# Double-buffering the routed token rows and their slot indices, with the expert scatter spread over two attention trips

A Trainium2 kernel in raw Bass, reviewed for correctness before it was run.

## The reference

~~~python
import numpy as np
import jax
import jax.numpy as jnp
def _softmax(x, axis=-1):
    return jax.nn.softmax(x, axis=axis)
def _gelu(x):
    return jax.nn.gelu(x, approximate=True)
def _silu(x):
    return jax.nn.silu(x)
def _sigmoid(x):
    return jax.nn.sigmoid(x)
def _layernorm(x, axis=-1, eps=1e-05):
    m = jnp.mean(x, axis=axis, keepdims=True)
    v = jnp.var(x, axis=axis, keepdims=True)
    return (x - m) / jnp.sqrt(v + eps)
def _scatter_add(tgt, idx, src, axis=0):
    return tgt.at[idx].add(src)
def _segment_sum(src, seg, n):
    return jax.ops.segment_sum(src, seg, n)
kernel_name = 'mk_adj_ffn_d1_adj_r2_06478b'
def setup_inputs(seed: int=0):
    np.random.seed(seed)
    _w = jnp.asarray
    def _rec_inputs():
        import jax
        import jax.numpy as jnp
        _gk = jax.random.key(seed)
        x = -0.0002928 + 1 * jax.random.normal(jax.random.fold_in(_gk, 1), (16, 512, 256), jnp.float32)
        _a = jax.random.bernoulli(jax.random.fold_in(_gk, 2), 0.03125, (16, 512, 512))
        _a = jnp.logical_or(_a, jnp.swapaxes(_a, -1, -2))
        _a = jnp.logical_or(_a, jnp.eye(512, dtype=bool))
        adj = _a.astype(jnp.int32)
        return (x, adj)
    x, adj = _rec_inputs()
    def _L0_gnn_setup():
        import jax, jax.numpy as jnp
        import numpy as np
        B, N, H, NH = (8, 512, 256, 8)
        DK = H // NH
        key = jax.random.key(seed)
        ks = jax.random.split(key, 6)
        x = jax.random.normal(ks[0], (B, N, H), dtype=jnp.float32)
        adj = jax.random.randint(ks[1], (B, N, N), 0, 2, dtype=jnp.int32)
        adj = jnp.maximum(adj, jnp.eye(N, dtype=jnp.int32)[None])
        s = 1.0 / np.sqrt(H)
        Wq = jax.random.normal(ks[2], (H, H), dtype=jnp.float32) * s
        Wk = jax.random.normal(ks[3], (H, H), dtype=jnp.float32) * s
        Wv = jax.random.normal(ks[4], (H, H), dtype=jnp.float32) * s
        Wg = jax.random.normal(ks[5], (H, 2 * H), dtype=jnp.float32) * (1.0 / np.sqrt(2 * H))
        bg = jnp.zeros((H,), dtype=jnp.float32)
        return {'x': x, 'adj': adj, 'Wq': Wq, 'Wk': Wk, 'Wv': Wv, 'Wg': Wg, 'bg': bg}
    _L0_gnn_all = _L0_gnn_setup()
    _L0_gnn_in = {k: v for k, v in _L0_gnn_all.items() if k in ('Wq', 'Wk', 'Wv', 'Wg', 'bg')}
    del _L0_gnn_all
    def _L0_ffn_setup():
        import jax, jax.numpy as jnp
        import numpy as np
        B, T, H = (2, 1024, 256)
        E, K, INTER = (8, 2, 512)
        key = jax.random.key(seed)
        ks = jax.random.split(key, 8)
        s_h = 1.0 / np.sqrt(H)
        s_i = 1.0 / np.sqrt(INTER)
        return {'x': jax.random.normal(ks[0], (B, T, H), dtype=jnp.float32), 'router_w': jax.random.normal(ks[1], (H, E), dtype=jnp.float32) * s_h, 'Wg': jax.random.normal(ks[2], (E, H, INTER), dtype=jnp.float32) * s_h, 'Wu': jax.random.normal(ks[3], (E, H, INTER), dtype=jnp.float32) * s_h, 'Wd': jax.random.normal(ks[4], (E, INTER, H), dtype=jnp.float32) * s_i, 'Sg': jax.random.normal(ks[5], (H, INTER), dtype=jnp.float32) * s_h, 'Su': jax.random.normal(ks[6], (H, INTER), dtype=jnp.float32) * s_h, 'Sd': jax.random.normal(ks[7], (INTER, H), dtype=jnp.float32) * s_i}
    _L0_ffn_all = _L0_ffn_setup()
    _L0_ffn_in = {k: v for k, v in _L0_ffn_all.items() if k in ('router_w', 'Wg', 'Wu', 'Wd', 'Sg', 'Su', 'Sd')}
    del _L0_ffn_all
    return {'x': x, 'adj': adj, 'L0_gnn_Wq': _L0_gnn_in['Wq'], 'L0_gnn_Wk': _L0_gnn_in['Wk'], 'L0_gnn_Wv': _L0_gnn_in['Wv'], 'L0_gnn_Wg': _L0_gnn_in['Wg'], 'L0_gnn_bg': _L0_gnn_in['bg'], 'L0_ffn_router_w': _L0_ffn_in['router_w'], 'L0_ffn_Wg': _L0_ffn_in['Wg'], 'L0_ffn_Wu': _L0_ffn_in['Wu'], 'L0_ffn_Wd': _L0_ffn_in['Wd'], 'L0_ffn_Sg': _L0_ffn_in['Sg'], 'L0_ffn_Su': _L0_ffn_in['Su'], 'L0_ffn_Sd': _L0_ffn_in['Sd']}
def reference(x, adj, L0_gnn_Wq, L0_gnn_Wk, L0_gnn_Wv, L0_gnn_Wg, L0_gnn_bg, L0_ffn_router_w, L0_ffn_Wg, L0_ffn_Wu, L0_ffn_Wd, L0_ffn_Sg, L0_ffn_Su, L0_ffn_Sd):
    import jax
    import jax.numpy as jnp
    def _L0_gnn_ref(x, adj, Wq, Wk, Wv, Wg, bg):
        import jax, jax.numpy as jnp
        import numpy as np
        B, N, H, NH = (8, 512, 256, 8)
        DK = H // NH
        b, n, h = x.shape
        q = (x @ Wq.T).reshape(b, n, NH, DK)
        k = (x @ Wk.T).reshape(b, n, NH, DK)
        v = (x @ Wv.T).reshape(b, n, NH, DK)
        scores = jnp.einsum('bqhd,bkhd->bhqk', q, k) / jnp.sqrt(jnp.float32(DK))
        mask = (adj != 0)[:, None, :, :]
        scores = jnp.where(mask, scores, -jnp.inf)
        attn = jax.nn.softmax(scores, axis=-1)
        c = jnp.einsum('bhqk,bkhd->bqhd', attn, v).reshape(b, n, h)
        gate = jax.nn.sigmoid(jnp.concatenate([c, x], axis=2) @ Wg.T + bg)
        return gate * x + (1.0 - gate) * c
    def _L0_ffn_ref(x, router_w, Wg, Wu, Wd, Sg, Su, Sd):
        import jax, jax.numpy as jnp
        import numpy as np
        B, T, H = (2, 1024, 256)
        E, K, INTER = (8, 2, 512)
        b, t, h = x.shape
        flat = x.reshape(b * t, h)
        n = flat.shape[0]
        full_scores = jax.nn.softmax(flat @ router_w, axis=-1)
        w, idx = jax.lax.top_k(full_scores, K)
        w = w / jnp.sum(w, axis=-1, keepdims=True)
        cw = jnp.zeros((n, E), dtype=flat.dtype).at[jnp.arange(n)[:, None], idx].add(w)
        g = jnp.einsum('nh,ehi->eni', flat, Wg)
        u = jnp.einsum('nh,ehi->eni', flat, Wu)
        y = jnp.einsum('eni,eih->enh', jax.nn.silu(g) * u, Wd)
        out = jnp.einsum('ne,enh->nh', cw, y)
        out = out + jax.nn.silu(flat @ Sg) * (flat @ Su) @ Sd
        return out.reshape(b, t, h)
    x = x + _L0_gnn_ref(_layernorm(x, axis=-1), adj, L0_gnn_Wq, L0_gnn_Wk, L0_gnn_Wv, L0_gnn_Wg, L0_gnn_bg)
    x = x + _L0_ffn_ref(_layernorm(x, axis=-1), L0_ffn_router_w, L0_ffn_Wg, L0_ffn_Wu, L0_ffn_Wd, L0_ffn_Sg, L0_ffn_Su, L0_ffn_Sd)
    return x
_drawn_inputs = setup_inputs
def setup_inputs(seed=0):
    import zlib
    import numpy as np
    out = dict(_drawn_inputs(seed))
    spreads = {'L0_gnn_bg': (0.0, 0.27)}
    factors = {}
    for name, (base, spread) in spreads.items():
        noise = np.random.default_rng([zlib.crc32(name.encode()), seed]).standard_normal(out[name].shape)
        drawn = base * np.exp(spread * noise) if base else spread * noise
        out[name] = jnp.asarray(drawn.astype(out[name].dtype))
    for name, factor in factors.items():
        out[name] = (out[name] * factor).astype(out[name].dtype)
    return out
~~~

## The kernel before

This version passed the check below.

Parts that the change does not touch are left out, as marked.

~~~python
from collections import namedtuple
from contextlib import ExitStack
import concourse.bass as bass
from concourse import mybir
P = 128
F32 = mybir.dt.float32
F32R = mybir.dt.float32r
BF16 = mybir.dt.bfloat16
I32 = mybir.dt.int32
U32 = mybir.dt.uint32
ALU = mybir.AluOpType
ACT = mybir.ActivationFunctionType
AX_X = mybir.AxisListType.X
LN_EPS = 1e-5
MASKED = -1e30
BLOCK = 512
XW = 256 + 4
UNIT_AT = {"L0": 0, "M0": 1, "Q1": 2, "K1": 4, "V0": 6, "V1": 8, "C0": 10, "C1": 11, "R0": 12, "Z0": 14, "Z1": 15, "Z2": 16,
           "Z3": 17, "P0": 18, "P1": 19, "Q0": 22, "K0": 24, "X0": 29, "X1": 30}
HALVES = "QKV"
ACT_AT = {"exp": 5}
DVE_AT = {"choose": 3, "mark": 4, "weigh": 6, "place": 14, "stat": 8, "var": 9, "bias0": 11, "bias1": 16, "gate": 19,
          "x1": 20, "stat2": 21, "var2": 23}
POOL_AT = {"diff": 8, "x1": 10, "rstd": 12, "xn": 13, "rstd2": 24, "xn2": 25}
SCATTER_AT = {17: [0, 1], 18: [2, 3], 19: [4], 20: [5], 21: [6], 22: [7]}
SEAM_BANKS = {"L0": 5, "M0": 5, "C0": 4, "C1": 5, "R0": 4, "Z0": 5, "Z1": 4, "Z2": 5, "Z3": 4, "X0": 5, "X1": 4}
LAST_BANKS = {"L0": 5, "M0": 4, "R0": 5}
SEAM_HEAD = 4
SHARED_AT = {21: 0, 24: 1, 27: 2}
FIRST_HIGH, FIRST_LOW = 24, 26
COUNT, SPLIT, TABLES, HALF_TABLES = 7, 8, 9, 10
Attention = namedtuple("Attention", "sync tensor scalar vector pool unit RT s_done t_free t_full pv s_rt g_full g_free "
                                    "s_st s_ref s_xnst")
Experts = namedtuple("Experts", "sync tensor scalar vector pool count")
def seam(nb, slots, count, slot, step, prepare=None):
    for b in range(-1, nb):
        for p in range(slots):
            slot(b, p)
            if prepare is not None and b == nb - 1:
                prepare(p)
    for p in range(SEAM_HEAD):
# ... lines 42 to 50 left out
def attention_phase(nc, sems, held, banks, x, adj, wqkv, wgate, bg, router_w, xn_dram, x1_dram, xt2_dram, xg_dram,
                    ident, msum, xn2, idx, s_scat, region):
    NB, N, D = x.shape
    NT = N // P
    NH = 8
    DK = D // NH
    KF = D // P
    HPT = P // DK
    SCALE = float(DK) ** -0.5
    E = router_w.shape[1]
    TURN = 3
    EXP = 1
    EVAC = 4
    PV = 12
    BACK = 21
    RING = 8
    GRP = 4
    TB_ = 2 * GRP
    HALF = 2 * P
    POS = NH * NT
    if True:
        def sb(name, shape, dt=F32):
            return held.enter_context(nc.sbuf_tensor(name, shape, dt))
        def sem(name):
            return sems.enter_context(nc.semaphore(name))
        S = banks[0:2]
        T = banks[2:4]
        C = banks[4]
        G = banks[5:8]
        QH, QL, KH, KL = range(4)
        SR = 3 * DK
# ... lines 82 to 184 left out
        RT_MAX = NT
        RT_IX = RT_MAX + NT
        RT_EF = RT_IX + 1
        RT_OH = RT_EF + 1
        RT_MB = RT_OH + 1
        RT_DL = RT_MB + 1
        RT_MSD = RT_DL + 1
        RT_EA = RT_MSD + 1
        RT_W0 = RT_EA + 1
        RT_W1 = RT_W0 + 3
        RT_MS = RT_W1 + 1
        RT_PICK = RT_MS + 1
        RT_SLOT = RT_PICK + 1
        RT_IDX = RT_SLOT + 1
        RT = RT_IDX
# ... lines 200 to 203 left out
        UNITS = {p: name for name, p in sorted(UNIT_AT.items(), key=lambda x: x[1])}
        ORDER = list(UNITS.values())
        NU = len(ORDER)
        HI = [u for u in ORDER if u[0] in "PQKC"]
        PIECES = {p: [] for p in range(POS)}
        END_AT = {}
# ... lines 210 to 214 left out
        DONE = {p: [u for u in ORDER if END_AT[u] == p] for p in range(POS)}
# ... lines 216 to 247 left out
        def sync(sp):
# ... lines 249 to 251 left out
            sp.dma_start(diff[:, 0:3, :].rearrange("p i d -> p (i d)").rearrange("p (k n) -> p k n", k=1),
                         wqkv[P:2 * P, :].rearrange("(k p) n -> p k n", p=P)).then_inc(s_w, 16)
            sp.dma_start(x1[:, :, :], wgate.rearrange("(k p) n -> p k n", p=P)).then_inc(s_w, 16)
            sp.dma_start(rw[:, :, :], router_w.rearrange("(k p) e -> p k e", p=P)).then_inc(s_w, 16)
            sp.dma_start(bgt[:, :], bg.rearrange("(o d) -> o d", o=1).to_broadcast([P, D])).then_inc(s_w, 16)
# ... lines 257 to 260 left out
            def begin(b):
                par, att, pre, post = flags(b)
                B = b + 1
                A = b - 1
# ... lines 265 to 270 left out
                if pre:
# ... lines 272 to 277 left out
                    sp.dma_start(adj_i[:, :, :], (adj_t[B] if isinstance(B, int) else
                                 adj_t[bass.ds(B, 1)].rearrange("o p i n -> p (o i) n"))[:, 0:2]).then_inc(s_adj, 16)
                if post:
                    sp.wait_ge(s_d, A * 2)
# ... lines 282 to 291 left out
            def end(b):
                par, att, pre, post = flags(b)
                B = b + 1
                A = b - 1
                if pre:
# ... lines 297 to 302 left out
                    sp.dma_start(adj_i[:, :, :], (adj_t[B] if isinstance(B, int) else
                                 adj_t[bass.ds(B, 1)].rearrange("o p i n -> p (o i) n"))[:, 2:4]).then_inc(s_adj, 16)
                if post:
                    dyn = not isinstance(A, int)
                    sp.wait_ge(s_mix, A * 2 + 2)
                    sp.dma_start(x1_t[bass.ds(A, 1)].rearrange("o p i d -> p (o i) d")
                                 if dyn else x1_t[A], x1[:, :, :]).then_inc(s_st, 16)
                if pre:
                    if att:
# ... lines 312 to 318 left out
        def tensor(pe):
            pe.wait_ge(s_const, 9)
            def split(out, lh, ll, rh, rl, first, last):
                pe.matmul(out, lh, rh, start=first, stop=False)
                pe.matmul(out, lh, rl, start=False, stop=False)
                return pe.matmul(out, ll, rh, start=False, stop=last)
            def turn(out, src, kf):
                for i in range(NT):
                    last = pe.transpose(out[:, P * i:P * i + P], src[:, i, P * kf:P * kf + P], ident[:, :])
                return last
            def do_unit(b, par, name, piece, end):
                B, A = b + 1, b - 1
# ... lines 331 to 333 left out
                if piece == 0 and not (isinstance(b, int) and b == -1 and ORDER.index(name) < 2):
                    pe.wait_ge(g_free, unit(b, name) - (1 if b >= NB else 2))
                if name[0] == "P":
                    pe.wait_ge(s_xn, B * NT + NT)
# ... lines 338 to 356 left out
                elif name[0] == "Z":
                    if isinstance(b, int) and b == 1:
                        pe.wait_ge(s_set, 7)
                    tok = slice(P * k, P * k + P)
                    pe.matmul(o[:, 0:D], pick2[:, :], bg2[:, :], start=True, stop=False)
                    for kf in range(KF):
                        split(o[:, 0:D], xt_h[s][:, kf, tok], xt_l[s][:, kf, tok],
                              wg_h[:, KF + kf, :], wg_l[:, KF + kf, :], False, False)
                    for kf in range(KF):
                        pe.wait_ge(g_free, unit(b, f"C{kf}") + 1)
                        last = split(o[:, 0:D], ct_h[:, kf, tok], ct_l[:, kf, tok],
                                     wg_h[:, kf, :], wg_l[:, kf, :], False, kf == KF - 1)
                elif name[0] == "X":
                    pe.wait_ge(s_xn2, A * NT + NT)
                    last = turn(o, xn2, k)
                elif name[0] == "L":
                    zt = z[:, :, :].rearrange("p i d -> p (i d)")
                    for kf in range(KF):
                        pe.wait_ge(g_free, unit(b - 1, f"X{kf}") + 1)
                        for i in range(NT):
                            last = pe.matmul(o[DK * i:DK * i + DK, 0:P], rw_wide[:, kf, :],
                                             zt[:, N * kf + P * i:N * kf + P * i + P], start=kf == 0, stop=kf == KF - 1)
                elif name[0] == "M":
                    pe.wait_ge(g_free, unit(b, "L0") + 1)
                    last = pe.transpose(o[:, 0:P], lgt[:, :], ident[:, :])
                elif name[0] == "R":
                    pe.wait_ge(s_rt, (b - 2) * RT + RT_MB)
                    for i in range(NT):
                        pe.matmul(o[:, E * i:E * i + E], below[:, :], mb[:, i, :], start=True, stop=False)
                        for j in range(i):
                            pe.matmul(o[:, E * i:E * i + E], ones_b[:, :], mb[:, j, :], start=False, stop=False)
                        last = pe.matmul(o[:, E * i:E * i + E], ones_b[:, :], msum[:, :], start=False, stop=True)
                if end:
                    last.then_inc(g_full, 1)
            def at(b, p):
                par, att, pre, post = flags(b)
                if att:
# ... lines 394 to 400 left out
                    pe.matmul(S[p % 2][:, :], stack[0:SR, hd, 0, P * tq:P * tq + P], stack[0:SR, hd, 1, :],
                              start=True, stop=True).then_inc(s_full, 1)
                eb, ep, was = behind(b, p, TURN, att)
                if was:
# ... lines 405 to 408 left out
                    for kt in range(NT):
                        last = pe.transpose(T[ep % 2][:, P * kt:P * kt + P],
                                            pf[ep % RING][:, P * kt:P * kt + P], ident[:, :])
                    last.then_inc(t_full, 1)
                for name, piece, end in PIECES[p]:
                    if has(b, name, att, pre, post):
# ... lines 415 to 419 left out
                if was and ep % TB_ == 0:
# ... lines 421 to 426 left out
                    for kt in range(NT):
                        for j in range(GRP):
                            last = pe.matmul(C[DK * j:DK * j + DK, HALF * r:HALF * r + HALF],
                                             v[:, kt, GRP * g + j, :], pt[r][:, j, kt, :],
                                             start=kt == 0, stop=kt == NT - 1)
                    last.then_inc(pv, 1)
                eb, ep, was = behind(b, p, BACK + 1, att)
                if was and ep % 16 == 0:
                    g = ep // 16
                    pe.wait_ge(s_ct, eb * 2 + g + 1)
                    for i in range(NT):
                        last = pe.transpose(C[:, P * i:P * i + P], ct[g][:, P * i:P * i + P], ident[:, :])
                    last.then_inc(b_full, 1)
            return at
        def scalar(act):
            zf = z[:, :, :].rearrange("p i d -> p (i d)")
            df = diff[:, :, :].rearrange("p i d -> p (i d)")
            def evacuate(b, par, name):
                B, A = b + 1, b - 1
# ... lines 446 to 472 left out
            def at(b, p):
                par, att, pre, post = flags(b)
                A = b - 1
# ... lines 476 to 479 left out
                if first(b) and p == UNIT_AT["P1"] + 2:
                    act.activation(wg_h[:, :, :], x1[:, :, :], ACT.Copy).then_inc(s_set, 1)
                for name in DONE.get(p - 1, []):
                    if name[0] in "RVX":
# ... lines 484 to 527 left out
        def vector(dve):
            zf = z[:, :, :].rearrange("p i d -> p (i d)")
            df = diff[:, :, :].rearrange("p i d -> p (i d)")
            dve.memset(f32(pick2[:, :]), 0.0).then_inc(s_pick, 1)
            dve.wait_ge(s_pick, 1)
            dve.memset(f32(pick2[0:2, :]), 1.0).then_inc(s_set, 1)
            dve.memset(rw_wide[:, :, :], 0.0).then_inc(s_pick, 1)
            def split_qkv():
                dve.wait_ge(s_set, 3)
                dve.tensor_tensor(wqkv_l[:, 0, :], zf[:, 0:3 * D], f32(wqkv_h[:, 0, :]), ALU.subtract).then_inc(s_lo, 1)
                dve.tensor_tensor(wqkv_l[:, 1, :], df[:, 0:3 * D], f32(wqkv_h[:, 1, :]), ALU.subtract).then_inc(s_lo, 1)
            def prepare():
                dve.memset(msum[:, :], 0.0).then_inc(s_rt0, 1)
                dve.wait_ge(s_const, 9)
                dve.tensor_scalar(xn2[:, :, WT], tok_i[:, :], -float(N), None, ALU.add).then_inc(s_rt0, 1)
                dve.tensor_copy(iota_e[:, :], iota_i[:, :]).then_inc(s_rt0, 1)
                dve.wait_ge(s_rt0, 3)
                dve.tensor_scalar(start_e[:, :], iota_e[:, :], float(region), None, ALU.mult).then_inc(s_rt0, 1)
                dve.tensor_copy(bgh[:, :], bgt[:, :]).then_inc(s_set, 1)
                dve.wait_ge(s_pick, 2)
                dve.tensor_copy(rw_wide[:, :, 0:E], rw[:, :, :]).then_inc(s_pick, 1)
                dve.wait_ge(s_set, 5)
                dve.tensor_tensor(wg_l[:, :, :], x1[:, :, :], f32(wg_h[:, :, :]), ALU.subtract).then_inc(s_lo, 1)
                dve.tensor_tensor(bg2[:, :], bgt[:, :], f32(bgh[:, :]), ALU.subtract).then_inc(s_lo, 1)
                dve.wait_ge(s_lo, 4)
                dve.tensor_copy(bg2[0:1, :], bgh[0:1, :]).then_inc(s_lo, 1)
                dve.wait_ge(s_lo, 5)
                dve.wait_ge(s_rt0, 4)
                dve.wait_ge(s_pick, 3)
                dve.nop().then_inc(s_set, 2)
            def scores_mask(b, par, k):
                B = b + 1
                dve.wait_ge(s_adj, B * 32 + 16 * k + 16)
                if not isinstance(b, int) or b >= 1:
                    dve.wait_ge(s_done, b * POS)
                dve.tensor_scalar(bias_q[par][:, 2 * k:2 * k + 2, :], adj_i[:, :, :], 0.0, MASKED,
                                  ALU.is_equal, ALU.mult).then_inc(s_bias, 1)
            def first_batch():
                dve.wait_ge(s_x, 16)
                statistics(xn, stats, s_stat, 0, range(NT))
# ... lines 568 to 573 left out
            def low(b, par, name):
                B, A = b + 1, b - 1
# ... lines 576 to 615 left out
            def variance(st, m, va, s, base):
# ... lines 617 to 620 left out
                dve.wait_ge(s, base + 2 * NT)
                dve.tensor_scalar(va[:, :], m[:, :, 1], LN_EPS, None, ALU.add).then_inc(s, 1)
            def normalise(b, g):
                dve.wait_ge(b_full, b * 2 + g + 1)
# ... lines 625 to 636 left out
            def choose(A):
# ... lines 638 to 647 left out
                dve.wait_ge(s_rt, rt + RT_IX)
                dve.tensor_copy(ef[:, :, :], ix8[:, :, 0:2]).then_inc(s_rt, 1)
            def mark(A):
                rt = A * RT
                dve.wait_ge(s_rt, rt + RT_EF)
                oh = onehot[:, :, :]
                dve.tensor_tensor(oh, ef[:, :, :].rearrange("p i (k o) -> p (i k) o", o=1)
                                  .to_broadcast([P, 2 * NT, E]),
                                  iota_e[:, :].rearrange("p (o e) -> p o e", o=1)
                                  .to_broadcast([P, 2 * NT, E]), ALU.is_equal).then_inc(s_rt, 1)
                dve.wait_ge(s_rt, rt + RT_OH)
                ohk = oh.rearrange("p (i k) e -> p i k e", k=2)
                dve.tensor_tensor(mb[:, :, :], ohk[:, :, 0, :], ohk[:, :, 1, :], ALU.add).then_inc(s_rt, 1)
                dve.tensor_tensor(dl[:, :], mx8[:, :, 1], mx8[:, :, 0], ALU.subtract).then_inc(s_rt, 1)
                dve.wait_ge(s_rt, rt + RT_MB)
                dve.tensor_reduce(msd[:, :], mb[:, :, :].rearrange("p i e -> p e i"), AX_X,
                                  ALU.add).then_inc(s_rt, 1)
            def weigh(A):
                rt = A * RT
                wv = xn2[:, :, W0:W1 + 1]
                dve.wait_ge(s_el, A + 1)
                dve.wait_ge(s_scat, A * 16 * 2 * NT)
                dve.tensor_scalar(ea[:, :], el[:, :], 1.0, None, ALU.add).then_inc(s_rt, 1)
                dve.wait_ge(s_rt, rt + RT_EA)
                dve.reciprocal(wv[:, :, 0], ea[:, :]).then_inc(s_rt, 1)
                dve.wait_ge(s_rt, rt + RT_W0)
                dve.tensor_copy(xn2[:, :, WE], ef[:, :, 0]).then_inc(s_rt, 1)
                dve.tensor_scalar(xn2[:, :, WT], xn2[:, :, WT], float(N), None, ALU.add).then_inc(s_rt, 1)
                dve.tensor_tensor(wv[:, :, 1], el[:, :], wv[:, :, 0], ALU.mult).then_inc(s_rt, 1)
            def place(b, par):
                rt = (b - 2) * RT
                dve.wait_ge(g_full, unit(b, "R0") + 1)
                low(b, par, "R0")
                dve.tensor_tensor(msum[:, :], msum[:, :], msd[:, :], ALU.add).then_inc(s_rt, 1)
                dve.wait_ge(g_free, unit(b, "R0") + 1)
                oh = onehot[:, :, :].rearrange("p (i k) e -> p i k e", k=2)
                dve.tensor_tensor(pick[:, :, :, :], oh, posb[:, :, :].rearrange("p i (o e) -> p i o e", o=1)
                                  .to_broadcast([P, NT, 2, E]), ALU.mult).then_inc(s_rt, 1)
                dve.wait_ge(s_rt, rt + RT_PICK)
                sv = slot[:, :]
                dve.tensor_reduce(sv, pick[:, :, :, :].rearrange("p i k e -> p (i k) e"), AX_X,
                                  ALU.add).then_inc(s_rt, 1)
                dve.wait_ge(s_rt, rt + RT_SLOT)
                dve.tensor_copy(idx[:, :, :].rearrange("p i k -> p (i k)"), sv).then_inc(s_rt, 1)
            def at(b, p):
                par, att, pre, post = flags(b)
                B, A = b + 1, b - 1
                if att:
                    n = b * POS + p
                    r = p % RING
                    tq = tile_of(p)[3]
                    dve.wait_ge(s_full, n + 1)
                    if p == 0:
                        dve.wait_ge(s_bias, b * 2 + 2)
                    if not isinstance(b, int) or b > 0 or p >= RING:
                        dve.wait_ge(t_full, n + 1 - RING)
# ... lines 704 to 764 left out
        def pool(pool):
# ... lines 766 to 773 left out
                                   pattern=[[-1, P]], channel_multiplier=1).then_inc(s_const, 1)
            pool.affine_select(out=below[:, :], in_=below[:, :], compare_op=ALU.is_gt, fill=0.0, base=0,
                               pattern=[[1, P]], channel_multiplier=-1).then_inc(s_const, 1)
            pool.iota(iota_i[:, :], [[1, E]], base=0, channel_multiplier=0).then_inc(s_const, 1)
            pool.iota(tok_i[:, :], [[P, NT]], base=0, channel_multiplier=1).then_inc(s_const, 1)
            pool.wait_ge(s_half, 1)
            def scatter(A, j):
                if j == 0:
                    pool.wait_ge(s_rt, A * RT + RT_IDX)
                    pool.nop().then_inc(s_held_pool, 1)
                i, k = j // 2, j % 2
                pool.indirect_dma_start(
                    out=xg_dram, out_offset=bass.IndirectOffsetOnAxis(ap=idx[:, i, k:k + 1], axis=0),
                    in_=xn2[:, i, :], in_offset=None).then_inc(s_scat, 16)
            def at(b, p):
                par, att, pre, post = flags(b)
                B, A = b + 1, b - 1
                if p in SCATTER_AT and (2 <= b <= NB if isinstance(b, int) else True):
                    for j in SCATTER_AT[p]:
                        scatter(b - 2, j)
                if pre and p == POOL_AT["rstd"]:
                    pool.wait_ge(s_stat, B * (2 * NT + 1) + 2 * NT + 1)
                    pool.wait_ge(s_xn, B * NT)
                    pool.tensor_tensor(rstd[:, :], vr[:, :], mhalf[:, :], ALU.pow).then_inc(s_rstd, 1)
                if pre and p == POOL_AT["xn"] and not first(b):
                    pool.wait_ge(s_rstd, B + 1)
                    pool.nop().then_inc(s_held_pool, 1)
                    for i in range(NT):
                        pool.tensor_scalar(xn[:, i, :], xn[:, i, :], mv[:, i, 0:1], rstd[:, i:i + 1],
                                           ALU.subtract, ALU.mult).then_inc(s_xn, 1)
                if post and p in (POOL_AT["diff"], POOL_AT["x1"]):
                    pool.wait_ge(s_norm, A * 2 + 2)
                    pool.wait_ge(s_xp, A * 32 + 32)
                    if p == POOL_AT["diff"]:
                        pool.wait_ge(s_mix, A * 2)
                        pool.tensor_tensor(diff[:, :, :], xnp[:, :, :], c_tok[:, :, :],
                                           ALU.subtract).then_inc(s_d, 1)
                    else:
                        pool.wait_ge(s_st, A * 32)
                        pool.wait_ge(s_xn2, A * NT)
                        pool.tensor_tensor(x1[:, :, :], xp[:, :, :], c_tok[:, :, :],
                                           ALU.add).then_inc(s_d, 1)
                if post and p == POOL_AT["rstd2"]:
                    pool.wait_ge(s_stat2, A * (2 * NT + 1) + 2 * NT + 1)
                    pool.tensor_tensor(rstd2[:, :], vr2[:, :], mhalf[:, :], ALU.pow).then_inc(s_rstd2, 1)
                if post and p == POOL_AT["xn2"]:
                    pool.wait_ge(s_rstd2, A + 1)
                    pool.wait_ge(s_scat, A * 16 * 2 * NT)
                    pool.nop().then_inc(s_held_pool, 1)
                    for i in range(NT):
                        pool.tensor_scalar(xn2[:, i, 0:D], x1[:, i, :], mv2[:, i, 0:1], rstd2[:, i:i + 1],
                                           ALU.subtract, ALU.mult).then_inc(s_xn2, 1)
            return at, scatter
        return Attention(sync, tensor, scalar, vector, pool, unit, RT, s_done, t_free, t_full, pv, s_rt, g_full, g_free,
                         s_st, s_ref, s_xnst)
def ffn_phase(nc, sems, held, banks, att, w_dram, xt2_dram, x1_dram, xg_dram, out, ident, msum, s_scat, nb, slots,
              region, experts, inter):
    D = out.shape[1]
    TOKENS = nb * BLOCK
    KF = D // P
    MT = inter // P
    NT = BLOCK // P
    SH = nb
    HB = BLOCK // 2
    NHALF = experts - 1
    NF = ((2 * TOKENS + experts * (HB - 1)) // HB - NHALF) // 2
    NPAIR = NHALF // 2
    NL = NF + NPAIR
    NR = NF + NHALF
    NBLK = SH + NR
    assert NHALF % 2 == 1 and 2 * NF + NHALF == (2 * TOKENS + experts * (HB - 1)) // HB
    GU = 2 * KF * inter
    WC = GU + MT * D
    CH = WC // 3
    assert CH == KF * inter == MT * D
    assert SH % 2 == 0 and NR % 2 == 1 and NT % 2 == 0
    MAXB = TOKENS // BLOCK
# ... lines 851 to 861 left out
    UNUSED = experts * region
    if True:
        def sb(name, shape, dt=F32):
            return held.enter_context(nc.sbuf_tensor(name, shape, dt))
        def sem(name):
            return sems.enter_context(nc.semaphore(name))
        GB, UB, TB, OB = banks[0:2], banks[2:4], banks[4:6], banks[6:8]
# ... lines 869 to 934 left out
        RING = 4
# ... lines 936 to 968 left out
        TB_N = 20
        TH_N = 15
        K0 = 10
        K1 = K0 + 9
        TK = 5
        SW = 1
# ... lines 975 to 980 left out
        def wslot(s, shared):
            return SW if shared else s
        def pool(pool, scatter):
            pool.wait_ge(att.pv, nb * 4)
            pool.memset(fones[:, :], 1.0).then_inc(s_ones, 1)
# ... lines 986 to 995 left out
            for e in range(experts):
                for q in range(NT):
                    pool.indirect_dma_start(
                        out=xg_dram, out_offset=bass.IndirectOffsetOnAxis(ap=tidx[:, e, q:q + 1], axis=0),
                        in_=pad[:, q, :], in_offset=None).then_inc(s_tail, 16)
            def add(n, s, first):
                for j in range(2):
# ... lines 1003 to 1010 left out
                for i in range(tiles(n)):
                    pool.indirect_dma_start(
                        out=out, out_offset=bass.IndirectOffsetOnAxis(ap=ix[n % RING][:, i:i + 1], axis=0),
                        in_=yb[s][:, i, :], in_offset=None, compute_op=ALU.add).then_inc(s_acc, 16)
            for n in range(SH + 1, NBLK):
                add(n - 1, (n - 1) % 2, n == SH + 1)
            add(NBLK - 1, (NBLK - 1) % 2, False)
            pool.wait_ge(s_acc, acc(NR))
        def sync(sp):
# ... lines 1020 to 1022 left out
            def load_shared(n, s):
                sp.dma_start(flat(s), xt2_dram[n] if isinstance(n, int) else
                             xt2_dram[bass.ds(n, 1)].rearrange("o p c -> p (o c)")).then_inc(s_xb[s], 16)
            def load_x1(n, s):
                sp.dma_start(x1b[s][:, :, :], run_of(x1_dram, n)).then_inc(s_x1b[s], 16)
            def load_weights(n, s):
                r = n - SH
                c = place_of(r)
                e = sp.value_load((htab_e if is_half(r) else tab_e)[0:1, c:c + 1], min_val=0, max_val=experts - 1)
                sp.dma_start(raw[s][:, :], w_dram[bass.ds(e, 1)].rearrange("o p c -> p (o c)")).then_inc(s_raw[s], 16)
            def load_routed(n, s):
                r, tl = n - SH, tiles(n)
# ... lines 1035 to 1055 left out
            def body(n):
# ... lines 1057 to 1068 left out
                        sp.wait_ge(s_wl, parts(n - 1, False) + 3)
                    load_weights(n + 1, 1 - s)
                if after is not None:
                    if before:
                        sp.wait_ge(x_lo, n * KF)
                    else:
                        sp.wait_ge(x_full, (n - SH) * KF)
                    sp.nop().then_inc(s_held_sp, 1)
                    if after:
                        load_shared(n + 1, 1 - s)
                    else:
                        if isinstance(n, int) and n == SH - 1:
                            sp.wait_ge(s_scat, nb * 2 * NT * 16)
                            sp.wait_ge(s_tail, experts * NT * 16)
                            sp.wait_ge(s_pad, 32)
                        if not before:
                            sp.wait_ge(s_tk, (n - SH) * TK)
                            sp.nop().then_inc(s_held_sp, 1)
                        load_routed(n + 1, 1 - s)
                if n == HALF_TABLES:
                    sp.wait_ge(s_tb, TB_N)
                    sp.dma_start(out[TOKENS:TOKENS + BLOCK].rearrange("(q p) d -> p q d", p=P),
                                 pad[:, :, 0:D]).then_inc(s_pad, 16)
                    sp.dma_start(xg_dram[UNUSED:UNUSED + BLOCK].rearrange("(q p) d -> p q d", p=P),
                                 pad[:, :, :]).then_inc(s_pad, 16)
                if before:
# ... lines 1095 to 1103 left out
        def tensor(pe):
            def turn(n, s):
                pe.wait_ge(s_xb[s], (n - s) * 8 + 16)
                for k in range(KF):
# ... lines 1108 to 1111 left out
                    for i in range(tiles(n)):
                        last = pe.transpose(TB[k][:, P * i:P * i + P], xb[s][:, i, P * k:P * k + P], ident[:, :])
                    last.then_inc(x_full, 1)
            def split(out_, lh, ll, rh, rl, first, last):
                pe.matmul(out_, lh, rh, start=first, stop=False)
                pe.matmul(out_, lh, rl, start=False, stop=False)
                return pe.matmul(out_, ll, rh, start=False, stop=last)
            def gate_up(n, s, m, shared):
# ... lines 1120 to 1127 left out
                for w, (bank, free, full) in enumerate([(GB, s_sg, g_full), (UB, s_am, u_full)]):
# ... lines 1129 to 1132 left out
                    for k in range(KF):
                        c = CH * w + inter * k + P * m
                        last = split(bank[m % 2][:, 0:cols], wh[ws][:, c:c + P], wl[ws][:, c:c + P],
                                     xh[s][:, k, 0:cols], xl[s][:, k, 0:cols], k == 0, k == KF - 1)
                    last.then_inc(full, 1)
            def down(n, s, shared):
                ws = wslot(s, shared)
                pe.wait_ge(s_wl, parts(n, shared) + 3)
                pe.wait_ge(s_al, n * MT + MT)
                for j in range(2):
# ... lines 1143 to 1146 left out
                    for ii in range(tiles(n) // 2):
                        i = tiles(n) // 2 * j + ii
                        for m in range(MT):
                            c = 2 * CH + D * m
                            last = split(OB[j][:, D * ii:D * ii + D], ah[s][:, m, P * i:P * i + P],
                                         al[s][:, m, P * i:P * i + P], wh[ws][:, c:c + D], wl[ws][:, c:c + D],
                                         m == 0, m == MT - 1)
                    last.then_inc(y_full, 1)
            def count_tokens():
                pe.wait_ge(s_ones, 1)
                pe.wait_ge(att.s_rt, nb * att.RT)
                pe.wait_ge(att.g_free, att.unit(nb + 1, "R0") + 1)
                pe.matmul(TB[0][:, 0:experts], fones[:, :], msum[:, :], start=True, stop=True).then_inc(s_cnt, 1)
            def quarter(n, q):
                s, shared, before, after = flags(n)
# ... lines 1162 to 1172 left out
        def scalar(act):
# ... lines 1174 to 1185 left out
            def out_(n, s, first):
# ... lines 1187 to 1191 left out
                for j in range(2):
                    act.wait_ge(y_full, n * 2 + j + 1)
                    for ii in range(tiles(n) // 2):
                        i = tiles(n) // 2 * j + ii
                        last = act.activation(yb[s][:, i, :], OB[j][:, D * ii:D * ii + D], ACT.Copy,
                                              scale=wt[n % RING][:, i:i + 1])
                    last.then_inc(s_y[j], 1)
            def silu(n, s, m):
                k0 = n * MT + m
# ... lines 1201 to 1221 left out
        def vector(dve):
# ... lines 1223 to 1272 left out
            def take(n, s):
# ... lines 1274 to 1282 left out
                dve.tensor_copy(own[:, :], (hef if is_half(r) else tef)[:, c:c + 1]).then_inc(s_tk, 1)
                dve.tensor_copy(ix[n % RING][:, 0:tl], xb[s][:, 0:tl, WT]).then_inc(s_tk, 1)
                dve.wait_ge(s_tk, t0 + 2)
                dve.scalar_tensor_tensor(out=wa[:, 0:tl], in0=xb[s][:, 0:tl, WE], scalar=own[:, 0:1],
                                         in1=xb[s][:, 0:tl, W0], op0=ALU.is_equal, op1=ALU.mult).then_inc(s_tk, 1)
                dve.scalar_tensor_tensor(out=wb[:, 0:tl], in0=xb[s][:, 0:tl, WE], scalar=own[:, 0:1],
                                         in1=xb[s][:, 0:tl, W1], op0=ALU.not_equal, op1=ALU.mult).then_inc(s_tk, 1)
                dve.wait_ge(s_tk, t0 + 4)
                dve.tensor_tensor(wt[n % RING][:, 0:tl], wa[:, 0:tl], wb[:, 0:tl], ALU.add).then_inc(s_tk, 1)
            def count_blocks():
                dve.memset(pad[:, :, :], 0.0).then_inc(s_k, 1)
                dve.memset(px[:, :], 0.0).then_inc(s_k, 1)
                dve.memset(pr[:, :], float(UNUSED)).then_inc(s_k, 1)
                dve.wait_ge(s_k, K0)
                dve.tensor_copy(kf_[:, :], ki[:, :]).then_inc(s_k, 1)
                dve.tensor_scalar(kh_[:, :], ki[:, :], float(HB), None, ALU.add).then_inc(s_k, 1)
                dve.tensor_copy(sf[:, :], si[:, :]).then_inc(s_k, 1)
                dve.tensor_copy(of[:, :, :], oi[:, :, :]).then_inc(s_k, 1)
                dve.tensor_copy(ef[:, :], ei[:, :]).then_inc(s_k, 1)
                dve.tensor_copy(jf[:, :], ji[:, :]).then_inc(s_k, 1)
                dve.tensor_copy(tofff[:, :, :], toff[:, :, :]).then_inc(s_k, 1)
                dve.tensor_copy(pad[:, :, WT], padi[:, :]).then_inc(s_k, 1)
                dve.memset(ones_e[:, :], 1.0).then_inc(s_k, 1)
                dve.wait_ge(s_k, K1)
                dve.tensor_scalar(est[:, :], ef[:, :], float(region), None, ALU.mult).then_inc(s_k, 1)
                dve.tensor_scalar(jr[:, :], jf[:, :], float(BLOCK), None, ALU.mult).then_inc(s_k, 1)
                dve.wait_ge(s_k, K1 + 2)
                dve.wait_ge(s_cnt, 1)
# ... lines 1311 to 1337 left out
            def tables():
                dve.tensor_tensor(tstart[:, :], cnt[:, :], est[:, :], ALU.add).then_inc(s_k, 1)
                dve.tensor_scalar(trf[:, :], ge1[:, :, experts - 1], float(UNUSED), None, ALU.mult).then_inc(s_k, 1)
                chain(dve.tensor_tensor(rows[:, :, :], rows[:, :, :], ge0[:, :, :], ALU.mult))
                dve.tensor_tensor(ge1[:, :, :], ge0[:, :, :], over(ef[:, :], [P, NL, experts], "p (o e) -> p o e"),
# ... lines 1343 to 1428 left out
def program(nc, x, adj, wqkv, wgate, bg, router_w, w_all, out):
# ... lines 1430 to 1432 left out
    tokens = nb * n
    region = tokens + BLOCK
    assert XW == d + 4 and n == BLOCK
    xn_dram = nc.dram_tensor("xn_dram", (tokens, d), F32, kind="Internal").ap()
    x1_dram = nc.dram_tensor("x1_dram", (tokens, d), F32, kind="Internal").ap()
    xt2_dram = nc.dram_tensor("xt2_dram", (nb, P, n * d // P), F32, kind="Internal").ap()
    xg_dram = nc.dram_tensor("xg_dram", (experts * region + BLOCK, XW), F32, kind="Internal").ap()
    with ExitStack() as ctx:
        def sb(name, shape, dt=F32):
            return ctx.enter_context(nc.sbuf_tensor(name, shape, dt))
        ident = sb("ident", [P, P])
        msum = sb("msum", [P, experts], BF16)
        xn2 = sb("xn2", [P, n // P, XW])
        idx = sb("idx", [P, n // P, 2], U32)
        banks = [ctx.enter_context(nc.psum_tensor(f"bank{i}", [P, 512], F32)) for i in range(8)]
        s_scat = ctx.enter_context(nc.semaphore("s_scat"))
        slots = 8 * (n // P)
        with ExitStack() as held:
            att = attention_phase(nc, ctx, held, banks, x, adj, wqkv, wgate, bg, router_w, xn_dram, x1_dram, xt2_dram,
                                  xg_dram, ident, msum, xn2, idx, s_scat, region)
        with ExitStack() as held:
            ffn = ffn_phase(nc, ctx, held, banks, att, w_all, xt2_dram, x1_dram, xg_dram, out, ident, msum, s_scat, nb,
                            slots, region, experts, inter)
            block = held.enter_context(nc.Block())
            @block.sync
            def _(sp):
                begin, end = att.sync(sp)
                weights, first, second, body, finish = ffn.sync(sp)
# ... lines 1461 to 1496 left out
def kernel(x, adj, L0_gnn_Wq, L0_gnn_Wk, L0_gnn_Wv, L0_gnn_Wg, L0_gnn_bg, L0_ffn_router_w,
# ... lines 1498 to 1517 left out
    for name, a in arrays.items():
        a = np.ascontiguousarray(a)
        in_map[f"in_{name}"] = a
        args.append(nc.dram_tensor(f"in_{name}", a.shape, mybir.dt.from_np(a.dtype), kind="ExternalInput").ap())
    nb, n, d = arrays["x"].shape
    out = nc.dram_tensor("out_x", (nb * n + BLOCK, d), F32, kind="ExternalOutput").ap()
# ... lines 1524 to 1527 left out
~~~

## The change

Each batch's normalised rows and routing columns are scattered into the per-expert DRAM regions by eight indirect DMAs. Until now these were bunched in positions 17 to 22 of one trip, because a single row buffer had to drain before the next batch wrote it. The change keeps two copies of `xn2` and `idx`, chosen by batch parity, and gives each parity its own completion semaphore. The eight scatters can then be spread from position 16 of one trip to position 6 of the next, and a buffer is reclaimed two batches later.

~~~diff
--- before.py
+++ after.py
@@ -21,9 +21,9 @@
 ACT_AT = {"exp": 5}
 DVE_AT = {"choose": 3, "mark": 4, "weigh": 6, "place": 14, "stat": 8, "var": 9, "bias0": 11, "bias1": 16, "gate": 19,
           "x1": 20, "stat2": 21, "var2": 23}
 POOL_AT = {"diff": 8, "x1": 10, "rstd": 12, "xn": 13, "rstd2": 24, "xn2": 25}
-SCATTER_AT = {17: [0, 1], 18: [2, 3], 19: [4], 20: [5], 21: [6], 22: [7]}
+SCATTER_AT = {16: (0, 0), 19: (0, 1), 22: (0, 2), 27: (0, 3), 30: (0, 4), 1: (1, 5), 4: (1, 6), 6: (1, 7)}
 SEAM_BANKS = {"L0": 5, "M0": 5, "C0": 4, "C1": 5, "R0": 4, "Z0": 5, "Z1": 4, "Z2": 5, "Z3": 4, "X0": 5, "X1": 4}
 LAST_BANKS = {"L0": 5, "M0": 4, "R0": 5}
 SEAM_HEAD = 4
 SHARED_AT = {21: 0, 24: 1, 27: 2}
@@ -367,9 +367,9 @@
                         last = split(o[:, 0:D], ct_h[:, kf, tok], ct_l[:, kf, tok],
                                      wg_h[:, kf, :], wg_l[:, kf, :], False, kf == KF - 1)
                 elif name[0] == "X":
                     pe.wait_ge(s_xn2, A * NT + NT)
-                    last = turn(o, xn2, k)
+                    last = turn(o, xn2[A % 2], k)
                 elif name[0] == "L":
                     zt = z[:, :, :].rearrange("p i d -> p (i d)")
                     for kf in range(KF):
                         pe.wait_ge(g_free, unit(b - 1, f"X{kf}") + 1)
@@ -538,11 +538,13 @@
                 dve.tensor_tensor(wqkv_l[:, 1, :], df[:, 0:3 * D], f32(wqkv_h[:, 1, :]), ALU.subtract).then_inc(s_lo, 1)
             def prepare():
                 dve.memset(msum[:, :], 0.0).then_inc(s_rt0, 1)
                 dve.wait_ge(s_const, 9)
-                dve.tensor_scalar(xn2[:, :, WT], tok_i[:, :], -float(N), None, ALU.add).then_inc(s_rt0, 1)
+                for s in range(2):
+                    dve.tensor_scalar(xn2[s][:, :, WT], tok_i[:, :], float((s - 2) * N), None,
+                                      ALU.add).then_inc(s_rt0, 1)
                 dve.tensor_copy(iota_e[:, :], iota_i[:, :]).then_inc(s_rt0, 1)
-                dve.wait_ge(s_rt0, 3)
+                dve.wait_ge(s_rt0, 4)
                 dve.tensor_scalar(start_e[:, :], iota_e[:, :], float(region), None, ALU.mult).then_inc(s_rt0, 1)
                 dve.tensor_copy(bgh[:, :], bgt[:, :]).then_inc(s_set, 1)
                 dve.wait_ge(s_pick, 2)
                 dve.tensor_copy(rw_wide[:, :, 0:E], rw[:, :, :]).then_inc(s_pick, 1)
@@ -551,9 +553,9 @@
                 dve.tensor_tensor(bg2[:, :], bgt[:, :], f32(bgh[:, :]), ALU.subtract).then_inc(s_lo, 1)
                 dve.wait_ge(s_lo, 4)
                 dve.tensor_copy(bg2[0:1, :], bgh[0:1, :]).then_inc(s_lo, 1)
                 dve.wait_ge(s_lo, 5)
-                dve.wait_ge(s_rt0, 4)
+                dve.wait_ge(s_rt0, 5)
                 dve.wait_ge(s_pick, 3)
                 dve.nop().then_inc(s_set, 2)
             def scores_mask(b, par, k):
                 B = b + 1
@@ -663,17 +665,19 @@
                 dve.tensor_reduce(msd[:, :], mb[:, :, :].rearrange("p i e -> p e i"), AX_X,
                                   ALU.add).then_inc(s_rt, 1)
             def weigh(A):
                 rt = A * RT
-                wv = xn2[:, :, W0:W1 + 1]
+                xs = xn2[A % 2]
+                wv = xs[:, :, W0:W1 + 1]
                 dve.wait_ge(s_el, A + 1)
-                dve.wait_ge(s_scat, A * 16 * 2 * NT)
+                if A > 1:
+                    dve.wait_ge(s_scat[A % 2], A // 2 * 16 * 2 * NT)
                 dve.tensor_scalar(ea[:, :], el[:, :], 1.0, None, ALU.add).then_inc(s_rt, 1)
                 dve.wait_ge(s_rt, rt + RT_EA)
                 dve.reciprocal(wv[:, :, 0], ea[:, :]).then_inc(s_rt, 1)
                 dve.wait_ge(s_rt, rt + RT_W0)
-                dve.tensor_copy(xn2[:, :, WE], ef[:, :, 0]).then_inc(s_rt, 1)
-                dve.tensor_scalar(xn2[:, :, WT], xn2[:, :, WT], float(N), None, ALU.add).then_inc(s_rt, 1)
+                dve.tensor_copy(xs[:, :, WE], ef[:, :, 0]).then_inc(s_rt, 1)
+                dve.tensor_scalar(xs[:, :, WT], xs[:, :, WT], float(2 * N), None, ALU.add).then_inc(s_rt, 1)
                 dve.tensor_tensor(wv[:, :, 1], el[:, :], wv[:, :, 0], ALU.mult).then_inc(s_rt, 1)
             def place(b, par):
                 rt = (b - 2) * RT
                 dve.wait_ge(g_full, unit(b, "R0") + 1)
@@ -687,9 +691,9 @@
                 sv = slot[:, :]
                 dve.tensor_reduce(sv, pick[:, :, :, :].rearrange("p i k e -> p (i k) e"), AX_X,
                                   ALU.add).then_inc(s_rt, 1)
                 dve.wait_ge(s_rt, rt + RT_SLOT)
-                dve.tensor_copy(idx[:, :, :].rearrange("p i k -> p (i k)"), sv).then_inc(s_rt, 1)
+                dve.tensor_copy(idx[b % 2][:, :, :].rearrange("p i k -> p (i k)"), sv).then_inc(s_rt, 1)
             def at(b, p):
                 par, att, pre, post = flags(b)
                 B, A = b + 1, b - 1
                 if att:
@@ -782,16 +786,17 @@
                     pool.wait_ge(s_rt, A * RT + RT_IDX)
                     pool.nop().then_inc(s_held_pool, 1)
                 i, k = j // 2, j % 2
                 pool.indirect_dma_start(
-                    out=xg_dram, out_offset=bass.IndirectOffsetOnAxis(ap=idx[:, i, k:k + 1], axis=0),
-                    in_=xn2[:, i, :], in_offset=None).then_inc(s_scat, 16)
+                    out=xg_dram, out_offset=bass.IndirectOffsetOnAxis(ap=idx[A % 2][:, i, k:k + 1], axis=0),
+                    in_=xn2[A % 2][:, i, :], in_offset=None).then_inc(s_scat[A % 2], 16)
             def at(b, p):
                 par, att, pre, post = flags(b)
                 B, A = b + 1, b - 1
-                if p in SCATTER_AT and (2 <= b <= NB if isinstance(b, int) else True):
-                    for j in SCATTER_AT[p]:
-                        scatter(b - 2, j)
+                if p in SCATTER_AT:
+                    later, j = SCATTER_AT[p]
+                    if 0 <= b - 2 - later < NB - 1:
+                        scatter(b - 2 - later, j)
                 if pre and p == POOL_AT["rstd"]:
                     pool.wait_ge(s_stat, B * (2 * NT + 1) + 2 * NT + 1)
                     pool.wait_ge(s_xn, B * NT)
                     pool.tensor_tensor(rstd[:, :], vr[:, :], mhalf[:, :], ALU.pow).then_inc(s_rstd, 1)
@@ -817,12 +822,13 @@
                     pool.wait_ge(s_stat2, A * (2 * NT + 1) + 2 * NT + 1)
                     pool.tensor_tensor(rstd2[:, :], vr2[:, :], mhalf[:, :], ALU.pow).then_inc(s_rstd2, 1)
                 if post and p == POOL_AT["xn2"]:
                     pool.wait_ge(s_rstd2, A + 1)
-                    pool.wait_ge(s_scat, A * 16 * 2 * NT)
+                    if A > 1:
+                        pool.wait_ge(s_scat[A % 2], A // 2 * 16 * 2 * NT)
                     pool.nop().then_inc(s_held_pool, 1)
                     for i in range(NT):
-                        pool.tensor_scalar(xn2[:, i, 0:D], x1[:, i, :], mv2[:, i, 0:1], rstd2[:, i:i + 1],
+                        pool.tensor_scalar(xn2[A % 2][:, i, 0:D], x1[:, i, :], mv2[:, i, 0:1], rstd2[:, i:i + 1],
                                            ALU.subtract, ALU.mult).then_inc(s_xn2, 1)
             return at, scatter
         return Attention(sync, tensor, scalar, vector, pool, unit, RT, s_done, t_free, t_full, pv, s_rt, g_full, g_free,
                          s_st, s_ref, s_xnst)
@@ -1077,9 +1083,10 @@
                     if after:
                         load_shared(n + 1, 1 - s)
                     else:
                         if isinstance(n, int) and n == SH - 1:
-                            sp.wait_ge(s_scat, nb * 2 * NT * 16)
+                            for t in range(2):
+                                sp.wait_ge(s_scat[t], nb // 2 * 2 * NT * 16)
                             sp.wait_ge(s_tail, experts * NT * 16)
                             sp.wait_ge(s_pad, 32)
                         if not before:
                             sp.wait_ge(s_tk, (n - SH) * TK)
@@ -1441,12 +1448,12 @@
         def sb(name, shape, dt=F32):
             return ctx.enter_context(nc.sbuf_tensor(name, shape, dt))
         ident = sb("ident", [P, P])
         msum = sb("msum", [P, experts], BF16)
-        xn2 = sb("xn2", [P, n // P, XW])
-        idx = sb("idx", [P, n // P, 2], U32)
+        xn2 = [sb(f"xn2_{s}", [P, n // P, XW]) for s in range(2)]
+        idx = [sb(f"idx{s}", [P, n // P, 2], U32) for s in range(2)]
         banks = [ctx.enter_context(nc.psum_tensor(f"bank{i}", [P, 512], F32)) for i in range(8)]
-        s_scat = ctx.enter_context(nc.semaphore("s_scat"))
+        s_scat = [ctx.enter_context(nc.semaphore(f"s_scat{s}")) for s in range(2)]
         slots = 8 * (n // P)
         with ExitStack() as held:
             att = attention_phase(nc, ctx, held, banks, x, adj, wqkv, wgate, bg, router_w, xn_dram, x1_dram, xt2_dram,
                                   xg_dram, ident, msum, xn2, idx, s_scat, region)
~~~

## The check

The check is the build for the chip, then a run in the instruction-level simulator with its race detector on. The run must end, and the outputs must be finite and agree with the reference within bounds. The ways it can end:

A. it passes
B. a data race: two accesses to the same memory (SBUF, PSUM or DRAM) that nothing orders, a PSUM bank conflict among them
C. a semaphore race: a wait that different increments can meet, or an increment or clear that is not ordered with a wait and can change what the wait sees
D. deadlock or hang: instructions wait on each other for ever, whether the build finds the cycle, the simulator stops, or the run times out
E. NaN or inf turns up in an output or on the way
F. wrong values: finite, but they differ from the reference by more than the check allows
G. a read of memory that was never written or still holds another tile's data, or an access out of bounds
H. the build refuses the kernel: no space, an operand or instruction that the hardware rules do not allow, or a check of the builder such as low-precision accumulation
I. the chip stops the program with an error

## The review, before the run

Notation: NB = 16, NT = 4, and one batch adds 8·16 = 128 to its `s_scat` semaphore. Batch A is normalised on trip A+1 and routed on trip A+2. It is scattered as j = 0..4 on trip A+2 and j = 5..7 on trip A+3.

**Rows, `xn2[A % 2]`.** Pool rewrites columns 0:D on trip A+1 at position 25. The buffer's last scatter, `(A-2, 7)`, is issued on that same trip at position 6. Pool waits `s_scat[A % 2], A // 2 * 16 * 2 * NT`. For A = 2 and A = 3 this is 128, exactly one earlier batch of that parity. For A = 15 it is 896, which is batches 1, 3, …, 13. The awaited DMAs precede the wait in Pool order, so Pool cannot block itself. The old transposes of `xn2` precede those scatters through `s_rt`. A = 0 and 1 meet fresh buffers, so `if A > 1` is right.

**Routing columns.** `weigh(A)` runs on trip A+2 at position 6 behind the same count. All three scatters carried over from batch A-1 read the other buffer.

**Indices.** `place` writes `idx[b % 2]` with A = b-2, the parity that `scatter` reads. The write comes at position 14, after `weigh` has waited for batch A-2. The carried scatters of A-1 read the other `idx`.

**Semaphore counts.** The Trainium skill's page "DMA: Bandwidth & Descriptors" warns that early engine completions of a later DMA can satisfy a shared count. Here every wait equals all increments issued so far on that parity. The next increment comes from `scatter(A, 0)`, which waits for `A * RT + RT_IDX` and so follows `weigh(A)`. Each final total is 8·128 = 1024, matching `nb // 2 * 2 * NT * 16`.

**Lost ordering.** DVE used to learn at `weigh(A)` that batch A-1 had been scattered. `slot` and `pick` still have their `s_rt` waits, whose totals include every earlier batch. Pool's work on trip A+1 reaches DVE through `s_xn2`, the X transposes and the logits, all before `weigh`.

**Token numbers.** The start value is `tok + (s-2)*N`, and each use adds 2N. A = 0 gives tok, A = 1 gives tok+N, A = 2 gives tok+2N. These are exact in fp32.

**Uninitialised reads.** WT of both buffers is set in `prepare`; WE, W0 and W1 are set in `weigh`, and 0:D by Pool, all before the scatter.

**`s_rt0`.** There are now four increments before `start_e` and five after it. The waits became 4 and 5.

**Schedule.** Scatter positions 16, 19, 22, 27, 30, 1, 4, 6 avoid every `POOL_AT` position. Moving j = 0 from 17 to 16 still follows `place` at 14, which needs nothing from Pool at or after 16.

**Values.** Slots are unique and rows carry their token number, so spreading the DMAs changes no result.

**Least trusted: the tail.** Batch NB-2 needs j = 5..7 from `at(NB + 1, p)` at p = 1, 4, 6. Pool's driver is not shown. If it ended at trip NB, `s_scat[0]` would stop at 1024 − 48 = 976 and SP would wait for ever. The old guard `2 <= b <= NB` would have been pointless unless Pool is called beyond NB, and PE and DVE need trip NB+1 for the last routing. Batch NB-1 is kept out by `< NB - 1`, and `ffn.pool` still receives `scatter`, evidently for that batch.

**Space.** The change adds 4·260·4 + 32 = 4192 bytes per partition. Both phases' later allocations start after the shared tensors and shift together, so their overlap is kept. The total is not visible.

**Visible uses of the lists.** Every shown use of `xn2`, `idx` and `s_scat` is indexed, and `A` is a Python integer in the unrolled `seam`.

Chances: A 74%, B 5%, C 2%, D 10%, E 1%, F 2%, G 1%, H 4%, I 1%.

Forecast: A

## The result

The version passed the check. It also gave the right result on a Trainium2 chip.

## An earlier try

An earlier version of this change failed with a semaphore race:

~~~text
SemaphoreRace: Pool (I-29425) waits for semaphore $100 s_scat >= 128, which can be met by Pool (I-29362) (incremented it to 16), Pool (I-29365) (incremented it to 32), Pool (I-29368) (incremented it to 48), Pool (I-29379) (incremented it to 64), Pool (I-29382) (incremented it to 80), Pool (I-29385) (incremented it to 96), Pool (I-29388) (incremented it to 112), Pool (I-29391) (incremented it to 128) and also by Pool (I-29379) (incremented it to 64), Pool (I-29382) (incremented it to 80), Pool (I-29385) (incremented it to 96), Pool (I-29388) (incremented it to 112), Pool (I-29391) (incremented it to 128), Pool (I-29414) (incremented it to 144), Pool (I-29417) (incremented it to 160), Pool (I-29420) (incremented it to 176): on hardware the wait may pass after either.
~~~

From that version to this one:

~~~diff
--- before.py
+++ after.py
@@ -664,19 +664,19 @@
                 dve.wait_ge(s_rt, rt + RT_MB)
                 dve.tensor_reduce(msd[:, :], mb[:, :, :].rearrange("p i e -> p e i"), AX_X,
                                   ALU.add).then_inc(s_rt, 1)
             def weigh(A):
                 rt = A * RT
                 xs = xn2[A % 2]
                 wv = xs[:, :, W0:W1 + 1]
                 dve.wait_ge(s_el, A + 1)
                 if A > 1:
-                    dve.wait_ge(s_scat, (A - 1) * 16 * 2 * NT)
+                    dve.wait_ge(s_scat[A % 2], A // 2 * 16 * 2 * NT)
                 dve.tensor_scalar(ea[:, :], el[:, :], 1.0, None, ALU.add).then_inc(s_rt, 1)
                 dve.wait_ge(s_rt, rt + RT_EA)
                 dve.reciprocal(wv[:, :, 0], ea[:, :]).then_inc(s_rt, 1)
                 dve.wait_ge(s_rt, rt + RT_W0)
                 dve.tensor_copy(xs[:, :, WE], ef[:, :, 0]).then_inc(s_rt, 1)
                 dve.tensor_scalar(xs[:, :, WT], xs[:, :, WT], float(2 * N), None, ALU.add).then_inc(s_rt, 1)
                 dve.tensor_tensor(wv[:, :, 1], el[:, :], wv[:, :, 0], ALU.mult).then_inc(s_rt, 1)
             def place(b, par):
                 rt = (b - 2) * RT
@@ -782,19 +782,19 @@
             pool.iota(tok_i[:, :], [[P, NT]], base=0, channel_multiplier=1).then_inc(s_const, 1)
             pool.wait_ge(s_half, 1)
             def scatter(A, j):
                 if j == 0:
                     pool.wait_ge(s_rt, A * RT + RT_IDX)
                     pool.nop().then_inc(s_held_pool, 1)
                 i, k = j // 2, j % 2
                 pool.indirect_dma_start(
                     out=xg_dram, out_offset=bass.IndirectOffsetOnAxis(ap=idx[A % 2][:, i, k:k + 1], axis=0),
-                    in_=xn2[A % 2][:, i, :], in_offset=None).then_inc(s_scat, 16)
+                    in_=xn2[A % 2][:, i, :], in_offset=None).then_inc(s_scat[A % 2], 16)
             def at(b, p):
                 par, att, pre, post = flags(b)
                 B, A = b + 1, b - 1
                 if p in SCATTER_AT:
                     later, j = SCATTER_AT[p]
                     if 0 <= b - 2 - later < NB - 1:
                         scatter(b - 2 - later, j)
                 if pre and p == POOL_AT["rstd"]:
                     pool.wait_ge(s_stat, B * (2 * NT + 1) + 2 * NT + 1)
@@ -818,19 +818,19 @@
                         pool.wait_ge(s_xn2, A * NT)
                         pool.tensor_tensor(x1[:, :, :], xp[:, :, :], c_tok[:, :, :],
                                            ALU.add).then_inc(s_d, 1)
                 if post and p == POOL_AT["rstd2"]:
                     pool.wait_ge(s_stat2, A * (2 * NT + 1) + 2 * NT + 1)
                     pool.tensor_tensor(rstd2[:, :], vr2[:, :], mhalf[:, :], ALU.pow).then_inc(s_rstd2, 1)
                 if post and p == POOL_AT["xn2"]:
                     pool.wait_ge(s_rstd2, A + 1)
                     if A > 1:
-                        pool.wait_ge(s_scat, (A - 1) * 16 * 2 * NT)
+                        pool.wait_ge(s_scat[A % 2], A // 2 * 16 * 2 * NT)
                     pool.nop().then_inc(s_held_pool, 1)
                     for i in range(NT):
                         pool.tensor_scalar(xn2[A % 2][:, i, 0:D], x1[:, i, :], mv2[:, i, 0:1], rstd2[:, i:i + 1],
                                            ALU.subtract, ALU.mult).then_inc(s_xn2, 1)
             return at, scatter
         return Attention(sync, tensor, scalar, vector, pool, unit, RT, s_done, t_free, t_full, pv, s_rt, g_full, g_free,
                          s_st, s_ref, s_xnst)
 def ffn_phase(nc, sems, held, banks, att, w_dram, xt2_dram, x1_dram, xg_dram, out, ident, msum, s_scat, nb, slots,
               region, experts, inter):
@@ -1078,19 +1078,20 @@
                     if before:
                         sp.wait_ge(x_lo, n * KF)
                     else:
                         sp.wait_ge(x_full, (n - SH) * KF)
                     sp.nop().then_inc(s_held_sp, 1)
                     if after:
                         load_shared(n + 1, 1 - s)
                     else:
                         if isinstance(n, int) and n == SH - 1:
-                            sp.wait_ge(s_scat, nb * 2 * NT * 16)
+                            for t in range(2):
+                                sp.wait_ge(s_scat[t], nb // 2 * 2 * NT * 16)
                             sp.wait_ge(s_tail, experts * NT * 16)
                             sp.wait_ge(s_pad, 32)
                         if not before:
                             sp.wait_ge(s_tk, (n - SH) * TK)
                             sp.nop().then_inc(s_held_sp, 1)
                         load_routed(n + 1, 1 - s)
                 if n == HALF_TABLES:
                     sp.wait_ge(s_tb, TB_N)
                     sp.dma_start(out[TOKENS:TOKENS + BLOCK].rearrange("(q p) d -> p q d", p=P),
@@ -1445,19 +1446,19 @@
     xg_dram = nc.dram_tensor("xg_dram", (experts * region + BLOCK, XW), F32, kind="Internal").ap()
     with ExitStack() as ctx:
         def sb(name, shape, dt=F32):
             return ctx.enter_context(nc.sbuf_tensor(name, shape, dt))
         ident = sb("ident", [P, P])
         msum = sb("msum", [P, experts], BF16)
         xn2 = [sb(f"xn2_{s}", [P, n // P, XW]) for s in range(2)]
         idx = [sb(f"idx{s}", [P, n // P, 2], U32) for s in range(2)]
         banks = [ctx.enter_context(nc.psum_tensor(f"bank{i}", [P, 512], F32)) for i in range(8)]
-        s_scat = ctx.enter_context(nc.semaphore("s_scat"))
+        s_scat = [ctx.enter_context(nc.semaphore(f"s_scat{s}")) for s in range(2)]
         slots = 8 * (n // P)
         with ExitStack() as held:
             att = attention_phase(nc, ctx, held, banks, x, adj, wqkv, wgate, bg, router_w, xn_dram, x1_dram, xt2_dram,
                                   xg_dram, ident, msum, xn2, idx, s_scat, region)
         with ExitStack() as held:
             ffn = ffn_phase(nc, ctx, held, banks, att, w_all, xt2_dram, x1_dram, xg_dram, out, ident, msum, s_scat, nb,
                             slots, region, experts, inter)
             block = held.enter_context(nc.Block())
             @block.sync
~~~

## Why

**What the earlier try decides.** That version already had two row buffers and two index buffers, but one `s_scat`. Pool's wait was `pool.wait_ge(s_scat, (A - 1) * 16 * 2 * NT)`. A target of 128 means A = 2, and with `A = b - 1` that is trip 3, position 25.

By then Pool has issued eight scatters of batch 0: j = 0..4 on trip 2, and j = 5..7 at positions 1, 4 and 6 of trip 3. It has also issued j = 0..2 of batch 1 at positions 16, 19 and 22 of trip 3. That makes 11 DMAs, or 176, the last value in the message.

The tool lists two sets that reach 128: the first eight increments (16 to 128) and the last eight (64 to 176). When increments of batch 1's DMAs help to fill the count, DMAs of batch 0 may still be reading the buffer Pool is about to overwrite.

**Pool's wait now.** The increment is `.then_inc(s_scat[A % 2], 16)` and the wait is `pool.wait_ge(s_scat[A % 2], A // 2 * 16 * 2 * NT)`. At that same place exactly eight increments have been issued on `s_scat[0]` and the target is 128, so only the full set meets it. The three DMAs of batch 1 count on `s_scat[1]`. For A = 15 the target is 7·128 = 896, which is batches 1, 3, …, 13.

Keeping a factor of `A` on the split semaphore would ask for 256 at A = 2. The increments beyond 128 stand later in Pool's own order, so Pool would hang (not run).

**DVE's wait.** `weigh(A)` uses the same count. The next increment on that parity comes from `scatter(A, 0)`, which first waits `A * RT + RT_IDX`. Since `RT = RT_IDX`, that total includes the increments `weigh(A)` makes after its own wait. No later DMA can therefore help to meet it.

**Indices.** `place` on trip A+2 writes `idx[b % 2]` at position 14, after `weigh(A)` has seen batch A-2 complete. Batch A-1's scatters j = 5..7, issued earlier on that trip, read the other copy. With a single `idx`, nothing DVE waits for would cover those three (not run).

**Token numbers.** Each buffer starts at `float((s - 2) * N)` and adds `float(2 * N)` per use: -1024 + 1024 = 0 for batch 0, and -512 + 1024 = 512 for batch 1. Keeping the old `float(N)` would give batch 0 tokens 512 too low (not run).

**Setup counts.** The loop over `s` adds one `s_rt0` increment, and both waits moved, from 3 to 4 and from 4 to 5.

**The tail.** Batch 14's j = 5..7 need positions 1, 4 and 6 of trip 17. SP waits for `nb // 2 * 2 * NT * 16` = 1024 on each parity, exactly all that 64 scatters give. The run ended with right values, so all 128 scatters were issued, batch 15's included.

**Not settled.** The repair changed Pool's wait, DVE's wait and SP's final wait together, and the tool named only Pool's. The old final wait asked for the total of all increments and looks sound by count. Whether spreading the scatters gains time is not shown either.

## On a chip

The chip run gave the right result; it does not show whether rarer DMA completion orders are also safe there. The page "DMA: Bandwidth & Descriptors" of the Trainium skill says a DMA's engines finish independently and an intermediate semaphore value does not tell which bytes have landed. By the code's counts each `s_scat` wait asks for every increment that can have been issued, which does not depend on that order.

## The review in hindsight

The forecast of A was right. The step that decided it was "Here every wait equals all increments issued so far on that parity", followed by naming `scatter(A, 0)` as the next increment and showing that it comes after `weigh(A)`. Applied to a single `s_scat`, that test gives 176 issued against a wait for 128, which is the earlier try's failure.

The tail was named as least trusted, with the number 976 that a missing trip would leave. The argument for it was an inference from the old guard, because Pool's driver is not shown; the run confirmed it.

One real looseness: "Slots are unique" was stated under values without a line to support it. Lines that support it are printed: `R0` multiplies `mb` by `below` and `ones_b`, and `msum` by `ones_b`, which gives running positions per expert, and `start_e` holds `iota_e` times `region`; the line that joins the two is not shown. The claim that `A` is a Python integer was likewise taken from the visible start of `seam`; the build bore it out.

## What to carry to other kernels

When work is spread so that two batches' DMAs are in flight together, recount every wait on their completion semaphore: list all increments that can have been issued by then, not only those meant. If the issued total exceeds the target and a later DMA can be in flight together with one that the target counts, the later DMA can stand in for the earlier one; the Trainium skill's DMA page asks for one semaphore per in-flight slot. After splitting the semaphore, recount each target from the increments that the earlier uses of that slot give (here `A // 2` whole batches, not half of the old target), and check that the next increment on that slot comes only after the wait.
